# A change to a kernel

A Trainium2 kernel in Tile. Each change is traced through the code before it is run; then its result is given, and at the end why.

## The inputs

From the reference program:

~~~python
kernel_name = 'mk_flamingo_gated_d1_seqx_r4_e39b7e'
~~~

The reference program's inputs, by name, type and shape:

~~~text
x: float32 [8, 512, 256]
ctx_1024: float32 [8, 1601, 256]
g_xattn: float32 [1]
g_ffn: float32 [1]
L0_xattn_Wq: float32 [256, 256]
L0_xattn_Wk: float32 [256, 256]
L0_xattn_Wv: float32 [256, 256]
L0_xattn_Wo: float32 [256, 256]
L0_ffn_router_w: float32 [8, 256]
L0_ffn_w1: float32 [8, 256, 1024]
L0_ffn_w2: float32 [8, 1024, 256]
~~~

## The kernel

This version passes the check below.

~~~python
from contextlib import ExitStack
import concourse.bass as bass
import concourse.tile as tile
from concourse import mybir
from concourse._compat import with_exitstack
F32 = mybir.dt.float32
F32R = mybir.dt.float32r
I32 = mybir.dt.int32
U32 = mybir.dt.uint32
AF = mybir.ActivationFunctionType
ALU = mybir.AluOpType
AX = mybir.AxisListType
PS = bass.MemoryType.PSUM
DR = bass.MemoryType.DRAM
N, D, L, H, DH = 512, 256, 1601, 16, 16
E, HID = 8, 1024
NLT = 13
LP = 1602
CH = [(0, 384), (384, 384), (768, 384), (1152, 450)]
AHEAD = 3
BLK = 256
EPS = 1e-5
class Ordered:
    def __init__(self, tc, eng):
        self._tc, self._eng, self._last = tc, eng, None
    def pin(self):
        new, kind = [], self._eng.engine
        for i in reversed(self._tc.nc.cur_bb.bb.instructions):
            if i.engine == kind:
                if i.name == self._last:
                    break
                new.append(i)
            if len(new) > 24:
                break
        dep = mybir.DependencyInfo(mybir.DependencyClass.NoSync, mybir.DependencyReason.DATA)
        for i in reversed(new):
            if self._last is not None:
                self._tc.add_manual_dep(i, self._last, dep, reason="program order")
            self._last = i.name
    def __getattr__(self, name):
        f = getattr(self._eng, name)
        def g(*a, **k):
            r = f(*a, **k)
            self.pin()
            return r
        return g
@with_exitstack
def gated_xattn_moe(ctx: ExitStack, tc, x, ctxT, g1, g2, wqT, wkT, wvT, woT, rwT, w1, w2, cmat, crow, out):
    nc = tc.nc
    pe, ve, ac, po, sp = (Ordered(tc, e) for e in (nc.tensor, nc.vector, nc.scalar, nc.gpsimd, nc.sync))
    B = x.shape[0]
    T = B * N
    CAP = T
    NROW = E * CAP + BLK
    NBLK = (2 * T + E * (BLK - 1)) // BLK
    xnt = nc.dram_tensor("xn_table", (T + 128, D), F32).ap()
    lst = nc.dram_tensor("slot_list", (NROW, 2), I32).ap()
    const = ctx.enter_context(tc.tile_pool(name="const", bufs=1))
    actx = ExitStack()
    w = actx.enter_context(tc.tile_pool(name="w", bufs=1))
    dpool = actx.enter_context(tc.tile_pool(name="dscr", bufs=2, space=DR))
    cpool = actx.enter_context(tc.tile_pool(name="ctx", bufs=2))
    kstp = actx.enter_context(tc.tile_pool(name="kst", bufs=2))
    ktp = actx.enter_context(tc.tile_pool(name="kt", bufs=4))
    xp = actx.enter_context(tc.tile_pool(name="xp", bufs=1))
    sm = actx.enter_context(tc.tile_pool(name="sm", bufs=4))
    ep = actx.enter_context(tc.tile_pool(name="ep", bufs=3))
    sps = actx.enter_context(tc.tile_pool(name="sps", bufs=3, space=PS))
    avp = actx.enter_context(tc.tile_pool(name="avp", bufs=1, space=PS))
    mps = actx.enter_context(tc.tile_pool(name="mps", bufs=1, space=PS))
    XT, CT = {}, {}
    def load_x(b):
        xt = xp.tile([128, 4, D], F32, name=f"x{b}", tag="x")
        sp.dma_start(out=xt, in_=x[b].rearrange("(t p) d -> p t d", p=128))
        XT[b] = xt
    def load_ct(b, c):
        o, n = CH[c]
        ct = cpool.tile([128, 2, 450], F32, name=f"ct{b}_{c}", tag="ct")
        sp.dma_start(out=ct[:, :, 0:n], in_=ctxT[b].rearrange("(k p) l -> p k l", p=128)[:, :, o:o + n])
        CT[b, c] = ct
    ws = {}
    def load_w(nm, src, tmp=None):
        t = xp.tile([128, 2, D], F32, name="w" + nm, tag=tmp) if tmp else w.tile([128, 2, D], F32, name="w" + nm)
        sp.dma_start(out=t, in_=src.rearrange("(k p) f -> p k f", p=128))
        ws[nm] = t
    load_ct(0, 0)
    load_w("k", wkT, "an")
    load_w("v", wvT, "xnT2")
    load_ct(0, 1)
    load_x(0)
    ident = const.tile([128, 128], F32, name="ident")
    sp.dma_start(out=ident, in_=cmat[0])
    load_w("q", wqT)
    upper = const.tile([128, 128], F32, name="upper")
    sp.dma_start(out=upper, in_=cmat[1])
    rows = const.tile([128, 3, 64], F32, name="rows")
    sp.dma_start(out=rows, in_=crow)
    tg = const.tile([128, 2], F32, name="tg")
    sp.dma_start(out=tg[:, 0:1], in_=g1.rearrange("(a b) -> a b", a=1).to_broadcast([128, 1]))
    sp.dma_start(out=tg[:, 1:2], in_=g2.rearrange("(a b) -> a b", a=1).to_broadcast([128, 1]))
    load_w("o", woT)
    rw = w.tile([128, 2, E], F32, name="rw")
    sp.dma_start(out=rw, in_=rwT.rearrange("(k p) e -> p k e", p=128))
    iota8 = rows[:, 0, 0:E]
    ebase = rows[:, 1, 0:E]
    iotab = rows[:, 2, 0:NBLK]
    pidf = rows[:, 0, 63:64]
    mhalf = const.tile([128, 4], F32, name="mhalf")
    po.memset(mhalf, -0.5)
    ones = const.tile([128, 128], F32, name="ones")
    cum = const.tile([128, E], F32, name="cum")
    NV = 3
    qzs, vxs, vps = [], [], []
    for i in range(4):
        t = w.tile([128, 4, N], F32R, name=f"qz{i}")
        qzs.append(t)
    for i in range(2):
        t = w.tile([128, NLT, H, DH + 1], F32, name=f"vx{i}")
        vxs.append(t)
    for i in range(NV):
        t = w.tile([128, 4, 32], F32, name=f"vp{i}")
        vps.append(t)
    def zero_q(i):
        ve.memset(qzs[i].rearrange("p a n -> p (a n)").bitcast(F32), 0.0)
    def setup_rest():
        blank = xp.tile([128, 4, D], F32, name="blank", tag="an")
        z = blank[:, 3, :]
        po.memset(z, 0.0)
        li = blank.rearrange("p a d -> p (a d)")[:, 0:NROW // 64].bitcast(I32).rearrange("p (a c) -> p a c", c=2)
        ve.memset(li.rearrange("p a c -> p (a c)"), 0)
        ve.tensor_scalar(li[:, :, 0], li[:, :, 0], pidf, float(T), ALU.add, ALU.add)
        sp.dma_start(out=lst.rearrange("(a p) c -> p a c", p=128), in_=li)
        sp.dma_start(out=xnt[T:T + 128, :], in_=z)
        sp.dma_start(out=out[T:T + 128, :], in_=z)
    def misc(name):
        t = mps.tile([128, 512], F32, name=name, tag="misc")
        return t
    def ln_stats(src, nm):
        st = sm.tile([128, 4, 6], F32, name="st" + nm, tag="st", bufs=2)
        mv = sm.tile([128, 4, 2], F32, name="mv" + nm, tag="mv", bufs=2)
        for t in range(4):
            ve.bn_stats(st[:, t, :], src[:, t, :])
            ve.bn_aggr(mv[:, t, :], st[:, t, :])
            if t < 3:
                yield "ev", 0.4
        return mv
    def ln_apply(mv, src, dst, nm, gap=1):
        rs = sm.tile([128, 4], F32, name="rs" + nm, tag="rs", bufs=2)
        ng = sm.tile([128, 4], F32, name="nm" + nm, tag="nmn", bufs=2)
        po.tensor_scalar(rs, mv[:, :, 1], EPS, None, ALU.add)
        po.tensor_scalar(ng, mv[:, :, 0], -1.0, None, ALU.mult)
        yield "wait", gap
        po.tensor_tensor(rs, rs, mhalf, ALU.pow)
        for t in range(4):
            yield "wait", gap
            po.tensor_scalar(dst[:, t, :], src[:, t, :], ng[:, t:t + 1], rs[:, t:t + 1], ALU.add, ALU.mult)
        yield "wait", gap
    def transposed(src, dst, nm):
        for k in range(2):
            yield "pe", 0.5
            ps = misc(f"{nm}_{k}")
            for t in range(4):
                pe.transpose(ps[:, 128 * t:128 * t + 128], src[:, t, 128 * k:128 * k + 128], ident)
            yield "ev", 0.6
            ve.tensor_copy(dst[:, k, :], ps)
    class Lane:
        def __init__(self):
            self.q, self.req, self.ready, self.at = [], None, 0, -1
    posts, preps, back = Lane(), Lane(), Lane()
    lock = [None]
    def advance(lane):
        while lane.q:
            try:
                lane.req = next(lane.q[0])
                return
            except StopIteration:
                lane.q.pop(0)
                lane.req = None
    def add(lane, g):
        lane.q.append(g)
        if lane.req is None:
            advance(lane)
    evac_at = [-1]
    def fill(slot, pe_left, ev_left):
        moved = True
        while moved:
            moved = False
            for lane in ([lock[0], back] if lock[0] else [posts, preps, back]):
                if lane.req is None or lane.ready > slot:
                    continue
                kind, c = lane.req
                if kind == "wait":
                    lane.ready = slot + c
                    advance(lane)
                    moved = True
                    break
                if kind == "until":
                    if not c():
                        continue
                    advance(lane)
                    moved = True
                    break
                if kind == "pe" and pe_left >= c and evac_at[0] < slot:
                    pe_left -= c
                    advance(lane)
                    lane.at = slot
                    lock[0] = lane
                    moved = True
                    break
                if kind == "ev" and ev_left > 0 and lane.at < slot:
                    ev_left -= c
                    advance(lane)
                    if lock[0] is lane:
                        lock[0] = None
                        evac_at[0] = slot
                    moved = True
                    break
    open_splits = [0]
    def split_store(src, dst, n, dram):
        po.tensor_scalar(dst[:, 0, 0:n], src[:, 0:n], 1.0, 0.0, ALU.mult, ALU.add)
        yield "wait", 1
        po.tensor_tensor(dst[:, 1, 0:n], src[:, 0:n], dst[:, 0, 0:n].bitcast(F32), ALU.subtract)
        open_splits[0] -= 1
        yield "wait", 2
        sp.dma_start(out=dram, in_=dst[:, :, 0:n].bitcast(F32))
    def stage(b, nm, ps, n, scale, dram):
        if b == 0:
            qs = kstp.tile([128, 2, N], F32R, name="s" + nm, tag="kst")
            if scale == 1.0:
                ac.copy(qs[:, 0, 0:n], ps[:, 0:n])
                ve.tensor_tensor(qs[:, 1, 0:n], ps[:, 0:n], qs[:, 0, 0:n].bitcast(F32), ALU.subtract)
            else:
                ac.activation(qs[:, 0, 0:n], ps[:, 0:n], AF.Copy, scale=scale)
                ve.scalar_tensor_tensor(qs[:, 1, 0:n], ps[:, 0:n], scale, qs[:, 0, 0:n].bitcast(F32), ALU.mult, ALU.subtract)
            sp.dma_start(out=dram, in_=qs[:, :, 0:n].bitcast(F32))
        else:
            qr = kstp.tile([128, N], F32, name="r" + nm, tag="kraw")
            ac.activation(qr[:, 0:n], ps[:, 0:n], AF.Copy, scale=scale)
            qs = kstp.tile([128, 2, N], F32R, name="s" + nm, tag="kst")
            open_splits[0] += 1
            add(back, split_store(qr, qs, n, dram))
    def split_ct(b, c, gap):
        n = CH[c][1]
        ct = CT.pop((b, c))
        cs = cpool.tile([128, 2, 2, 450], F32R, name=f"cs{b}_{c}", tag="cs")
        if not gap:
            ac.copy(cs[:, 0, :, 0:n], ct[:, :, 0:n])
            ve.tensor_tensor(cs[:, 1, :, 0:n], ct[:, :, 0:n], cs[:, 0, :, 0:n].bitcast(F32), ALU.subtract)
        else:
            for k in range(2):
                yield "wait", gap
                po.tensor_scalar(cs[:, 0, k, 0:n], ct[:, k, 0:n], 1.0, 0.0, ALU.mult, ALU.add)
                yield "wait", gap
                po.tensor_tensor(cs[:, 1, k, 0:n], ct[:, k, 0:n], cs[:, 0, k, 0:n].bitcast(F32), ALU.subtract)
        yield "wait", gap
        CS[b, c] = cs
    CS = {}
    KD, QD = {}, {}
    def prep_q(b):
        xt = XT[b]
        yield "ev", 0.4
        mv = yield from ln_stats(xt, f"a{b}")
        yield from ln_apply(mv, xt, xt, f"a{b}", 1 if b else 0)
        xnT = xp.tile([128, 2, N], F32, name=f"xnT{b}", tag="xnT")
        yield from transposed(xt, xnT, f"tp{b}")
        qd = dpool.tile([2, D, N], F32, name=f"qd{b}", tag="qd")
        for m in range(2):
            yield "pe", 0.9
            ps = misc(f"qp{b}_{m}")
            for k in range(2):
                if k:
                    yield "pe", 0.9
                pe.matmul(ps, ws["q"][:, k, 128 * m:128 * m + 128], xnT[:, k, :], start=k == 0, stop=k == 1)
            yield "until", lambda: open_splits[0] < 2
            yield "ev", 0.5
            stage(b, f"q{b}_{m}", ps, N, -1.0 / 16.0, qd[:, 128 * m:128 * m + 128, :].rearrange("a p n -> p a n"))
        QD[b] = qd
    TERMS = ((0, 0), (0, 1), (1, 0))
    def prep_kv(b):
        kds = []
        for m in range(2):
            kd = dpool.tile([2, 128, L], F32, name=f"kd{b}_{m}", tag=f"kd{m}")
            kds.append(kd)
        vx = vxs[b % 2]
        for c, (o, n) in enumerate(CH):
            if b == 0:
                if c + 1 < len(CH) and (b, c + 1) not in CT:
                    load_ct(b, c + 1)
                drain(split_ct(b, c, 0))
            yield "until", lambda: (b, c) in CS
            cs = CS.pop((b, c))
            if b > 0 and c + 1 < len(CH):
                if c + 2 < len(CH):
                    load_ct(b, c + 2)
                add(back, split_ct(b, c + 1, 1))
            for m in range(2):
                yield "pe", 0.95
                ps = misc(f"kp{b}_{c}_{m}")
                i = 0
                for k in range(2):
                    for a, d in TERMS:
                        pe.matmul(ps[:, 0:n], ws["ks"][:, a, k, 128 * m:128 * m + 128], cs[:, d, k, 0:n], start=i == 0, stop=i == 5)
                        i += 1
                yield "until", lambda: open_splits[0] < 2
                yield "ev", 0.4
                w_ = min(n, L - o)
                stage(b, f"k{b}_{c}_{m}", ps, w_, 1.0, kds[m][:, :, o:o + w_].rearrange("a p l -> p a l"))
            lts = list(range(o // 128, (o + n - 2) // 128 + 1))
            for g in range(0, len(lts), 2):
                sub = lts[g:g + 2]
                ps = None
                for u, lt in enumerate(sub):
                    lo, r = 128 * lt - o, min(128, L - 128 * lt)
                    yield "pe", 0.7
                    if ps is None:
                        ps = misc(f"vq{b}_{lt}")
                    i = 0
                    for k in range(2):
                        for a, d in TERMS:
                            pe.matmul(ps[0:r, 256 * u:256 * u + 256], cs[:, d, k, lo:lo + r], ws["vs"][:, a, k, :], start=i == 0, stop=i == 5)
                            i += 1
                rs = [min(128, L - 128 * lt) for lt in sub]
                if len(set(rs)) == 1:
                    groups = [(0, sub[0], len(sub), rs[0])]
                else:
                    groups = [(u, lt, 1, rs[u]) for u, lt in enumerate(sub)]
                for u, lt, q, r in groups:
                    yield "ev", 0.6
                    ve.tensor_copy(vx[0:r, lt:lt + q, :, 0:DH], ps[0:r, 256 * u:256 * (u + q)].rearrange("p (s h d) -> p s h d", s=q, d=DH))
        KD[b, 0], KD[b, 1] = kds
    def prep(b):
        load_x(b)
        load_ct(b, 0)
        load_ct(b, 1)
        yield "wait", 6
        add(back, split_ct(b, 0, 1))
        yield from prep_q(b)
        yield from prep_kv(b)
    KT = {}
    def load_heads(b, hg):
        kt = ktp.tile([128, 2, L], F32R, name=f"kt{b}_{hg}", tag="kt")
        qz = qzs[hg]
        kd, qd = KD[b, hg // 2], QD[b]
        f0 = 64 * (hg % 2)
        for par in range(2):
            for r in range(4):
                p0 = 64 * par + 16 * r
                s = kd[r // 2, f0:f0 + 64, :].rearrange("(p a d) l -> a d p l", p=2, a=2)[par]
                sp.dma_start(out=kt[p0:p0 + 16, :, :].bitcast(F32), in_=s)
                s = qd[r % 2, 64 * hg:64 * hg + 64, :].rearrange("(p a d) n -> a d p n", p=2, a=2)[par]
                sp.dma_start(out=qz[p0:p0 + 16].rearrange("q (p a) n -> q a p n", a=2)[:, par].bitcast(F32), in_=s)
        KT[b, hg] = kt
    AN = {}
    open_av = [0]
    scattered = [False]
    def save_av(b, hg, a):
        avs = sm.tile([128, N], F32, name=f"avs{b}_{hg}", tag="avs", bufs=1)
        ac.copy(avs, a)
        open_av[0] += 1
        return post_hg(b, hg, avs)
    def post_hg(b, hg, avs):
        yield "wait", 1
        if hg == 0:
            an = xp.tile([128, 4, D], F32, name=f"an{b}", tag="an")
            AN[b] = an
        yield "pe", 0.5
        ps = misc(f"avt{b}_{hg}")
        for t in range(4):
            pe.transpose(ps[:, 128 * t:128 * t + 128], avs[:, 128 * t:128 * t + 128], ident)
        open_av[0] -= 1
        v = ps.rearrange("p (t j c) -> p t j c", t=4, j=4)
        yield "ev", 0.6
        rd = sm.tile([128, 4, 4], F32, name=f"rd{b}_{hg}", tag="rd", bufs=2)
        ve.reciprocal(rd, v[:, :, :, DH])
        ve.tensor_tensor(AN[b][:, :, 64 * hg:64 * hg + 64].rearrange("p t (j d) -> p t j d", d=DH), v[:, :, :, 0:DH],
                         rd.unsqueeze(3).to_broadcast([128, 4, 4, DH]), ALU.mult)
        if hg == 3:
            yield "wait", 1
            yield from post(b)
    def post(b):
        an = AN[b]
        x1 = xp.tile([128, 4, D], F32, name=f"x1{b}", tag="x1")
        sp.dma_start(out=x1, in_=x[b].rearrange("(t p) d -> p t d", p=128))
        anT = xp.tile([128, 2, N], F32, name=f"anT{b}", tag="xnT2")
        yield from transposed(an, anT, f"at{b}")
        yield "wait", 1
        for g in range(2):
            ps = None
            for i in range(2):
                t = 2 * g + i
                yield "pe", 0.9
                if ps is None:
                    ps = misc(f"op{b}_{g}")
                for k in range(2):
                    pe.matmul(ps[:, 256 * i:256 * i + 256], anT[:, k, 128 * t:128 * t + 128], ws["o"][:, k, :], start=k == 0, stop=k == 1)
            yield "ev", 0.6
            ve.scalar_tensor_tensor(x1[:, 2 * g:2 * g + 2, :].rearrange("p a d -> p (a d)"), ps, tg[:, 0:1],
                                    x1[:, 2 * g:2 * g + 2, :].rearrange("p a d -> p (a d)"), ALU.mult, ALU.add)
        yield "ev", 0.4
        mv = yield from ln_stats(x1, f"f{b}")
        sp.dma_start(out=out[N * b:N * b + N, :].rearrange("(t p) d -> p t d", p=128), in_=x1)
        xn = xp.tile([128, 4, D], F32, name=f"xm{b}", tag="an")
        yield from ln_apply(mv, x1, xn, f"f{b}")
        sp.dma_start(out=xnt[N * b:N * b + N, :].rearrange("(t p) d -> p t d", p=128), in_=xn)
        xnT = xp.tile([128, 2, N], F32, name=f"xmT{b}", tag="xnT2")
        yield from transposed(xn, xnT, f"xt{b}")
        yield "wait", 1
        yield "pe", 0.9
        ps = misc(f"lg{b}")
        for t in range(4):
            for k in range(2):
                pe.matmul(ps[:, E * t:E * t + E], xnT[:, k, 128 * t:128 * t + 128], rw[:, k, :], start=k == 0, stop=k == 1)
        yield "ev", 0.1
        lg = sm.tile([128, 4, E], F32, name=f"lgs{b}", tag="lg", bufs=1)
        ve.tensor_copy(lg.rearrange("p t e -> p (t e)"), ps[:, 0:4 * E])
        yield "ev", 0.6
        mx = sm.tile([128, 4, 8], F32, name=f"mx{b}", tag="mx", bufs=1)
        ix = sm.tile([128, 4, 8], U32, name=f"ix{b}", tag="ix", bufs=1)
        for t in range(4):
            ve.max(mx[:, t, :], lg[:, t, :])
            ve.max_index(ix[:, t, :], mx[:, t, :], lg[:, t, :])
        ee = sm.tile([128, 4], F32, name=f"ee{b}", tag="ee", bufs=2)
        po.tensor_tensor(ee, mx[:, :, 1], mx[:, :, 0], ALU.subtract)
        yield "ev", 0.4
        ixf = sm.tile([128, 2, 4], F32, name=f"ixf{b}", tag="ixf", bufs=2)
        ve.tensor_copy(ixf, ix[:, :, 0:2].rearrange("p t k -> p k t"))
        oh = sm.tile([128, 2, 4, E], F32, name=f"oh{b}", tag="oh", bufs=1)
        for k in range(2):
            ve.tensor_tensor(oh[:, k], iota8.unsqueeze(1).to_broadcast([128, 4, E]),
                             ixf[:, k, :].unsqueeze(2).to_broadcast([128, 4, E]), ALU.is_equal)
        ac.activation(ee, ee, AF.Exp)
        wt = sm.tile([128, 2, 4], F32, name=f"wt{b}", tag="wt", bufs=2)
        po.tensor_scalar(wt[:, 0, :], ee, 1.0, None, ALU.add)
        ms = sm.tile([128, 4, E], F32, name=f"ms{b}", tag="ms", bufs=1)
        po.tensor_tensor(ms, oh[:, 0], oh[:, 1], ALU.add)
        cs = sm.tile([128, 4, E], F32, name=f"cs{b}", tag="cs", bufs=1)
        for t in range(4):
            po.tensor_copy(cs[:, t, :], cum)
            po.tensor_tensor(cum, cum, ms[:, t, :], ALU.add)
        yield "wait", 2
        yield "pe", 0.9
        ps = misc(f"rk{b}")
        for t in range(4):
            pe.matmul(ps[:, E * t:E * t + E], upper, ms[:, t, :], start=True, stop=False)
            pe.matmul(ps[:, E * t:E * t + E], ones, cs[:, t, :], start=False, stop=True)
        yield "ev", 0.3
        rk = sm.tile([128, 4, E], F32, name=f"rks{b}", tag="rk", bufs=1)
        ve.tensor_tensor(rk, ps[:, 0:4 * E].rearrange("p (t e) -> p t e", e=E), ebase.unsqueeze(1).to_broadcast([128, 4, E]), ALU.add)
        ve.reciprocal(wt[:, 0, :], wt[:, 0, :])
        for k in range(2):
            po.tensor_tensor(oh[:, k], oh[:, k], rk, ALU.mult)
        yield "wait", 1
        yield "ev", 0.3
        df = sm.tile([128, 2, 4], F32, name=f"df{b}", tag="df", bufs=2)
        ve.tensor_reduce(df, oh, AX.X, ALU.add)
        di = sm.tile([128, 8], I32, name=f"di{b}", tag="di", bufs=2)
        ve.tensor_copy(di, df.rearrange("p k t -> p (k t)"))
        po.tensor_tensor(wt[:, 1, :], ee, wt[:, 0, :], ALU.mult)
        en = sm.tile([128, 8, 2], I32, name=f"en{b}", tag="en", bufs=2)
        po.tensor_scalar(en[:, :, 1].bitcast(F32), wt.rearrange("p k t -> p (k t)"), tg[:, 1:2], None, ALU.mult)
        for t in range(4):
            po.tensor_scalar(en[:, t::4, 0], pidf.to_broadcast([128, 2]), float(N * b + 128 * t), None, ALU.add)
        for i in range(8):
            yield "wait", 2
            sc = po.indirect_dma_start(out=lst, out_offset=bass.IndirectOffsetOnAxis(di[:, i:i + 1], 0),
                                       in_=en[:, i, :], in_offset=None, bounds_check=NROW - 1, oob_is_err=False)
            if scattered[0]:
                tc.declare_no_dep(sc.ins, group="slots", reason="every row of the list is written by one scatter")
            tc.add_to_no_dep_group("slots", sc.ins)
            scattered[0] = True
    def drain(g):
        for _ in g:
            pass
    for nm in ("k", "v"):
        t = w.tile([128, 2, 2, D], F32R, name=f"w{nm}s")
        ac.copy(t[:, 0], ws[nm])
        ve.tensor_tensor(t[:, 1], ws[nm], t[:, 0].bitcast(F32), ALU.subtract)
        ws[nm + "s"] = t
    for t in vps:
        po.memset(t.rearrange("p a n -> p (a n)"), 0.0)
    for t in vxs:
        po.memset(t[:, :, :, DH], 1.0)
    po.memset(cum, 0.0)
    po.memset(ones, 1.0)
    ac.activation(tg, tg, AF.Tanh)
    zero_q(0)
    drain(prep_q(0))
    zero_q(1)
    drain(prep_kv(0))
    load_heads(0, 0)
    load_heads(0, 1)
    zero_q(2)
    zero_q(3)
    load_heads(0, 2)
    load_heads(0, 3)
    setup_rest()
    its = [(b, hg, lt) for b in range(B) for hg in range(4) for lt in range(NLT)]
    NP = 2 * len(its)
    S, ET, RC, NM = {}, {}, {}, {}
    av = [None]
    todo = [(b, hg) for b in range(1, B) for hg in range(4)]
    s_done = set()
    def rows_of(lt):
        return min(128, L - 128 * lt)
    def emit_s(p):
        if p >= NP:
            return
        b, hg, lt = its[p // 2]
        pr = p % 2
        r = rows_of(lt)
        s = sps.tile([128, 2, N], F32, name=f"s{p}", tag="s")
        S[p] = s
        for h in range(2):
            pe.matmul(s[0:r, h, :], KT[b, hg][:, pr, 128 * lt:128 * lt + r], qzs[hg][:, 2 * pr + h, :], start=True, stop=True)
        if lt == NLT - 1 and pr == 1:
            s_done.add((b, hg))
    def emit_max(p):
        if p >= NP:
            return
        r = rows_of(its[p // 2][2])
        nm = sm.tile([128, 2], F32, name=f"nm{p}", tag="nm")
        ve.tensor_reduce(nm[0:r], S[p][0:r], AX.X, ALU.min)
        NM[p] = nm
    def emit_av(it):
        b, hg, lt = its[it]
        r = rows_of(lt)
        if lt == 0:
            a = avp.tile([128, N], F32, name=f"av{it}", tag="av")
            av[0] = a
        e = ET.pop(it)
        for j in range(4):
            pe.matmul(av[0][32 * j:32 * j + 32, :], vps[it % NV][0:r, j, :], e[0:r, j, :], start=lt == 0, stop=lt == NLT - 1)
    for p in range(AHEAD):
        emit_s(p)
    emit_max(0)
    emit_max(1)
    ended = None
    for p in range(NP):
        if p % 104 == 104 - AHEAD - 8 and p + 104 < NP:
            q = p
            if preps.req: print("FORCE", p, posts.req, preps.req, len(preps.q))
            while preps.req or back.req:
                fill(q, 9.0, 9.0)
                q += 1
        it, pr = p // 2, p % 2
        b, hg, lt = its[it]
        r = rows_of(lt)
        emit_max(p + 2)
        if pr == 0:
            e = ep.tile([128, 4, N], F32, name=f"e{it}", tag="e")
            ET[it] = e
            rc = sm.tile([128, 4], F32, name=f"rc{it}", tag="rc")
            RC[it] = rc
        s, nm = S.pop(p), NM.pop(p)
        rc = RC[it]
        for h in range(2):
            j = 2 * pr + h
            ac.activation(ET[it][0:r, j, :], s[0:r, h, :], AF.Exp, bias=nm[0:r, h:h + 1], scale=-1.0, accum_out=rc[0:r, j:j + 1])
        if pr == 1:
            ve.reciprocal(rc[0:r], rc[0:r])
            po.tensor_tensor(vps[it % NV][0:r, :, 0:DH + 1], vxs[b % 2][0:r, lt, 4 * hg:4 * hg + 4, :],
                             rc[0:r].unsqueeze(2).to_broadcast([r, 4, DH + 1]), ALU.mult)
        if ended is not None:
            q = p
            while open_av[0]:
                fill(q, 9.0, 9.0)
                q += 1
            add(posts, save_av(*ended))
            ended = None
        emit_s(p + AHEAD)
        if pr == 0 and it > 0:
            emit_av(it - 1)
            if lt == 0:
                ended = (*its[it - 1][:2], av[0])
        if hg == 0 and lt == 1 and pr == 0 and b + 1 < B:
            add(preps, prep(b + 1))
        fill(p, 0.95 if pr == 1 else 0.0, 0.6)
        while todo:
            b2, h2 = todo[0]
            if (b2 > 0 and (b2 - 1, h2) not in s_done) or (b2, h2 // 2) not in KD or b2 not in QD:
                break
            todo.pop(0)
            print("load", p, b2, h2)
            load_heads(b2, h2)
    emit_av(len(its) - 1)
    add(posts, save_av(*its[-1][:2], av[0]))
    p = NP
    while posts.req or preps.req or back.req:
        fill(p, 9.0, 9.0)
        p += 1
    actx.close()
    fctx = ExitStack()
    fc = fctx.enter_context(tc.tile_pool(name="fc", bufs=1))
    wp = fctx.enter_context(tc.tile_pool(name="fw", bufs=2))
    fp = fctx.enter_context(tc.tile_pool(name="fp", bufs=2))
    tps = fctx.enter_context(tc.tile_pool(name="tps", bufs=2, space=PS))
    hps = fctx.enter_context(tc.tile_pool(name="hps", bufs=3, space=PS))
    yps = fctx.enter_context(tc.tile_pool(name="yps", bufs=2, space=PS))
    ps = tps.tile([128, 512], F32, name="cnt", tag="t")
    pe.matmul(ps[:, 0:E], ones, cum, start=True, stop=True)
    ci = fc.tile([128, E], I32, name="ci")
    ve.tensor_scalar(ci, ps[:, 0:E], float(BLK - 1), None, ALU.add)
    ve.tensor_scalar(ci, ci, 8, None, ALU.arith_shift_right)
    nb = fc.tile([128, E], F32, name="nb")
    ve.tensor_copy(nb, ci)
    cb = fc.tile([128, E], F32, name="cb")
    ve.tensor_copy(cb[:, 0:1], nb[:, 0:1])
    for e in range(1, E):
        ve.tensor_tensor(cb[:, e:e + 1], cb[:, e - 1:e], nb[:, e:e + 1], ALU.add)
    be = fc.tile([128, NBLK], F32, name="be")
    bs = fc.tile([128, NBLK], F32, name="bs")
    tmp = fc.tile([128, NBLK], F32, name="tmp")
    ve.memset(be, 0.0)
    ve.memset(bs, 0.0)
    for e in range(E):
        ve.tensor_scalar(tmp, iotab, cb[:, e:e + 1], None, ALU.is_ge)
        ve.tensor_tensor(be, be, tmp, ALU.add)
        ve.scalar_tensor_tensor(bs, tmp, nb[:, e:e + 1], bs, ALU.mult, ALU.add)
    ve.tensor_tensor(bs, iotab, bs, ALU.subtract)
    ve.tensor_scalar(bs, bs, float(BLK), None, ALU.mult)
    ve.scalar_tensor_tensor(bs, be, float(CAP), bs, ALU.mult, ALU.add)
    bi = fc.tile([128, 2, NBLK], I32, name="bi")
    ve.tensor_scalar(bi[:, 0, :], bs, float(E * CAP), None, ALU.min)
    ve.tensor_scalar(bi[:, 1, :], be, float(E - 1), None, ALU.min)
    IDS, XR, XS, WA, WB, WAS, WBS, HS = {}, {}, {}, {}, {}, {}, {}, {}
    def reg(j, i, top):
        v = nc.sync.value_load(bi[0:1, j, i:i + 1], min_val=0, max_val=top)
        sp.pin()
        return v
    def load_ids(i):
        if i < NBLK:
            t = fp.tile([128, 2, 2], I32, name=f"ids{i}", tag="ids", bufs=6)
            sp.dma_start(out=t, in_=lst[bass.DynSlice(reg(0, i, E * CAP), BLK), :].rearrange("(s p) c -> p s c", p=128))
            IDS[i] = t
    def load_wa(i):
        if i < NBLK:
            t = wp.tile([128, 2, HID], F32, name=f"wa{i}", tag="wa")
            sp.dma_start(out=t, in_=w1[bass.DynSlice(reg(1, i, E - 1), 1), :, :].rearrange("o (k p) h -> p (o k) h", p=128))
            WA[i] = t
    def load_wb(i):
        if i < NBLK:
            t = wp.tile([128, 8, D], F32, name=f"wb{i}", tag="wb")
            sp.dma_start(out=t, in_=w2[bass.DynSlice(reg(1, i, E - 1), 1), :, :].rearrange("o (k p) h -> p (o k) h", p=128))
            WB[i] = t
    def gather(i):
        if i < NBLK:
            t = fp.tile([128, 2, D], F32, name=f"xr{i}", tag="xr", bufs=3)
            for s in range(2):
                po.indirect_dma_start(out=t[:, s, :], out_offset=None, in_=xnt, in_offset=bass.IndirectOffsetOnAxis(IDS[i][:, s, 0:1], 0),
                                      bounds_check=T + 127, oob_is_err=False)
            XR[i] = t
    def split_w(raw, out_, i, j, nm):
        if i >= NBLK:
            return
        if j == 0:
            t = wp.tile([128, 2, 2048], F32R, name=f"{nm}{i}", tag=nm)
            out_[i] = t
        src = raw[i].rearrange("p a b -> p (a b)")[:, 512 * j:512 * j + 512]
        dst = out_[i][:, :, 512 * j:512 * j + 512]
        ac.copy(dst[:, 0, :], src)
        ve.tensor_tensor(dst[:, 1, :], src, dst[:, 0, :].bitcast(F32), ALU.subtract)
        if j == 3:
            del raw[i]
    def xpose(i):
        if i >= NBLK:
            return
        xr = XR.pop(i)
        ps = tps.tile([128, 512], F32, name=f"xps{i}", tag="t")
        for k in range(2):
            for s in range(2):
                pe.transpose(ps[:, 256 * k + 128 * s:256 * k + 128 * s + 128], xr[:, s, 128 * k:128 * k + 128], ident)
        xs = fp.tile([128, 2, 2, BLK], F32R, name=f"xs{i}", tag="xs")
        ac.copy(xs[:, 0].rearrange("p k n -> p (k n)"), ps)
        ve.tensor_tensor(xs[:, 1].rearrange("p k n -> p (k n)"), ps, xs[:, 0].rearrange("p k n -> p (k n)").bitcast(F32), ALU.subtract)
        XS[i] = xs
    def gemm1(i, g):
        if i >= NBLK:
            return
        if g == 0:
            t = fp.tile([128, 2, 8, BLK], F32R, name=f"hs{i}", tag="hs")
            HS[i] = t
        xs, wa, hs = XS[i], WAS[i].rearrange("p a (k h) -> p a k h", k=2), HS[i]
        ps = hps.tile([128, 2, BLK], F32, name=f"hp{i}_{g}", tag="h")
        for u in range(2):
            m = 2 * g + u
            n = 0
            for k in range(2):
                for a, c in TERMS:
                    pe.matmul(ps[:, u, :], wa[:, a, k, 128 * m:128 * m + 128], xs[:, c, k, :], start=n == 0, stop=n == 5)
                    n += 1
        gl = fp.tile([128, 2, BLK], F32, name=f"gl{i}_{g}", tag="gl", bufs=3)
        ac.activation(gl, ps, AF.Gelu)
        ac.copy(hs[:, 0, 2 * g:2 * g + 2, :], gl)
        ve.tensor_tensor(hs[:, 1, 2 * g:2 * g + 2, :], gl, hs[:, 0, 2 * g:2 * g + 2, :].bitcast(F32), ALU.subtract)
        if g == 3:
            del XS[i], WAS[i]
    def gemm2(i, s):
        hs, wb = HS[i], WBS[i].rearrange("p a (k c) -> p a k c", k=8)
        ps = yps.tile([128, D], F32, name=f"yp{i}_{s}", tag="y")
        n = 0
        for k in range(8):
            for a, c in TERMS:
                pe.matmul(ps, hs[:, a, k, 128 * s:128 * s + 128], wb[:, c, k, :], start=n == 0, stop=n == 23)
                n += 1
        return ps
    def put(i, s, ps):
        ids = IDS[i]
        ys = fp.tile([128, D], F32, name=f"ys{i}_{s}", tag="ys", bufs=4)
        ve.tensor_scalar(ys, ps, ids[:, s, 1:2].bitcast(F32), None, ALU.mult)
        po.indirect_dma_start(out=out, out_offset=bass.IndirectOffsetOnAxis(ids[:, s, 0:1], 0), in_=ys, in_offset=None,
                              bounds_check=T + 127, oob_is_err=True, compute_op=ALU.add)
    for i in range(4):
        load_ids(i)
        if i < 3:
            load_wa(i) if i < 2 else None
        if i < 2:
            load_wb(i)
    for i in range(3):
        gather(i)
    for j in range(4):
        split_w(WA, WAS, 0, j, "was")
    load_wa(2)
    xpose(0)
    for g in range(4):
        gemm1(0, g)
        split_w(WA, WAS, 1, g, "was")
    xpose(1)
    for j in range(4):
        split_w(WB, WBS, 0, j, "wbs")
    for i in range(NBLK):
        load_ids(i + 4)
        load_wa(i + 3)
        load_wb(i + 2)
        gather(i + 3)
        for g in range(4):
            gemm1(i + 1, g)
            split_w(WA, WAS, i + 2, g, "was")
        xpose(i + 2)
        p0 = gemm2(i, 0)
        for j in range(3):
            split_w(WB, WBS, i + 1, j, "wbs")
        put(i, 0, p0)
        p1 = gemm2(i, 1)
        split_w(WB, WBS, i + 1, 3, "wbs")
        put(i, 1, p1)
        del HS[i], WBS[i]
    fctx.close()
_INS = ["x", "ctx_1024", "g_xattn", "g_ffn", "L0_xattn_Wq", "L0_xattn_Wk", "L0_xattn_Wv", "L0_xattn_Wo", "L0_ffn_router_w", "L0_ffn_w1", "L0_ffn_w2"]
def _layout(inputs):
    import numpy as np
    c = np.ascontiguousarray
    B = inputs["x"].shape[0]
    a = {
        "x": c(inputs["x"]),
        "ctxT": c(np.pad(np.transpose(inputs["ctx_1024"], (0, 2, 1)), ((0, 0), (0, 0), (0, LP - L)))),
        "g1": c(inputs["g_xattn"]),
        "g2": c(inputs["g_ffn"]),
        "wqT": c(np.transpose(inputs["L0_xattn_Wq"])),
        "wkT": c(np.transpose(inputs["L0_xattn_Wk"])),
        "wvT": c(np.transpose(inputs["L0_xattn_Wv"])),
        "woT": c(np.transpose(inputs["L0_xattn_Wo"])),
        "rwT": c(np.transpose(inputs["L0_ffn_router_w"])),
        "w1": c(inputs["L0_ffn_w1"]),
        "w2": c(inputs["L0_ffn_w2"]),
    }
    cm = np.zeros((2, 128, 128), np.float32)
    cm[0] = np.eye(128)
    cm[1] = np.triu(np.ones((128, 128)), 1)
    cr = np.zeros((128, 3, 64), np.float32)
    cr[:, 0, 0:E] = np.arange(E)
    cr[:, 0, 63] = np.arange(128)
    cr[:, 1, 0:E] = np.arange(E) * (B * N)
    cr[:, 2, :] = np.arange(64)
    a["cmat"], a["crow"] = cm, cr
    return a
def kernel(**inputs):
    import numpy as np
    import concourse.bacc as bacc
    from concourse.bass_utils import run_bass_kernel_spmd
    arrays = _layout({k: np.asarray(inputs[k]) for k in _INS})
    B = arrays["x"].shape[0]
    nc = bacc.Bacc("TRN2", target_bir_lowering=False, num_devices=1)
    args = [nc.dram_tensor(k, a.shape, mybir.dt.from_np(a.dtype), kind="ExternalInput").ap() for k, a in arrays.items()]
    o = nc.dram_tensor("out", (B * N + 128, D), F32, kind="ExternalOutput").ap()
    with tile.TileContext(nc) as tc:
        gated_xattn_moe(tc, *args, o)
    r = run_bass_kernel_spmd(nc, [arrays], core_ids=[0])
    return r.results[0]["out"][:B * N].reshape(B, N, D)
~~~

## The check

Each version is built for the chip and then run in the instruction-level simulator with its race detector on. The run must end, and the outputs must be finite and agree with the reference within bounds. A version can fail by a data race, a semaphore race, a deadlock, NaN or inf, wrong values, a read of memory that it has not written, or a refusal by the build. The simulator fills memory that was never written with NaN and refuses most reads of bytes that still belong to an earlier tile. Tile gives a tile its slot at its first write; tiles of one tag take their slots in the order in which the code first writes them, while other ready work may be reordered; a deadlock over slots is found when the kernel is built. The race detector takes semaphore waits and drains, with what follows from them, as order. Queue order serves between TensorE's matmuls and transposes, except in the row-tile case below; on another engine it does not order a compute instruction's write after an earlier compute instruction's read, whatever the distance. It also counts as data races, when nothing orders them, two engines on one PSUM bank and 32-partition quadrant, reads included; two matmuls from different row tiles of one tiling mode into one bank and quadrant; and two Pool instructions in which different Q7 cores both read or both write the same 16 partitions, the cores being counted from each operand's start partition. A wait on an engine's compute instruction covers its earlier compute instructions. Most reads of SBUF or PSUM bytes last written under another tensor's name are refused, padding included.

## Change 1, to the kernel above

~~~diff
--- before.py
+++ after.py
@@ -140,9 +140,10 @@
         mv = sm.tile([128, 4, 2], F32, name="mv" + nm, tag="mv", bufs=2)
         for t in range(4):
             ve.bn_stats(st[:, t, :], src[:, t, :])
-            ve.bn_aggr(mv[:, t, :], st[:, t, :])
-            if t < 3:
-                yield "ev", 0.4
+            if t:
+                ve.bn_aggr(mv[:, t - 1, :], st[:, t - 1, :])
+            yield "ev", 0.4
+        ve.bn_aggr(mv[:, 3, :], st[:, 3, :])
         return mv
     def ln_apply(mv, src, dst, nm, gap=1):
         rs = sm.tile([128, 4], F32, name="rs" + nm, tag="rs", bufs=2)
@@ -181,7 +182,9 @@
         if lane.req is None:
             advance(lane)
     evac_at = [-1]
-    def fill(slot, pe_left, ev_left):
+    dve = [0.0]
+    def fill(slot, pe_left, ev_rate):
+        dve[0] = min(dve[0] + ev_rate, 0.6)
         moved = True
         while moved:
             moved = False
@@ -207,8 +210,9 @@
                     lock[0] = lane
                     moved = True
                     break
-                if kind == "ev" and ev_left > 0 and lane.at < slot:
-                    ev_left -= c
+                if kind in ("ev", "ea") and (kind == "ea" or dve[0] > 0) and lane.at < slot:
+                    if kind == "ev":
+                        dve[0] -= c
                     advance(lane)
                     if lock[0] is lane:
                         lock[0] = None
@@ -272,7 +276,7 @@
                     yield "pe", 0.9
                 pe.matmul(ps, ws["q"][:, k, 128 * m:128 * m + 128], xnT[:, k, :], start=k == 0, stop=k == 1)
             yield "until", lambda: open_splits[0] < 2
-            yield "ev", 0.5
+            yield "ea", 0.5
             stage(b, f"q{b}_{m}", ps, N, -1.0 / 16.0, qd[:, 128 * m:128 * m + 128, :].rearrange("a p n -> p a n"))
         QD[b] = qd
     TERMS = ((0, 0), (0, 1), (1, 0))
@@ -302,7 +306,7 @@
                         pe.matmul(ps[:, 0:n], ws["ks"][:, a, k, 128 * m:128 * m + 128], cs[:, d, k, 0:n], start=i == 0, stop=i == 5)
                         i += 1
                 yield "until", lambda: open_splits[0] < 2
-                yield "ev", 0.4
+                yield "ea", 0.4
                 w_ = min(n, L - o)
                 stage(b, f"k{b}_{c}_{m}", ps, w_, 1.0, kds[m][:, :, o:o + w_].rearrange("a p l -> p a l"))
             lts = list(range(o // 128, (o + n - 2) // 128 + 1))
@@ -329,13 +333,19 @@
                     ve.tensor_copy(vx[0:r, lt:lt + q, :, 0:DH], ps[0:r, 256 * u:256 * (u + q)].rearrange("p (s h d) -> p s h d", s=q, d=DH))
         KD[b, 0], KD[b, 1] = kds
     def prep(b):
-        load_x(b)
-        load_ct(b, 0)
-        load_ct(b, 1)
-        yield "wait", 6
+        if (b, 0) not in CT:
+            load_x(b)
+            load_ct(b, 0)
+            load_ct(b, 1)
+            yield "wait", 12
         add(back, split_ct(b, 0, 1))
         yield from prep_q(b)
+        if b + 1 < B:
+            load_x(b + 1)
         yield from prep_kv(b)
+        if b + 1 < B:
+            load_ct(b + 1, 0)
+            load_ct(b + 1, 1)
     KT = {}
     def load_heads(b, hg):
         kt = ktp.tile([128, 2, L], F32R, name=f"kt{b}_{hg}", tag="kt")
@@ -574,7 +584,7 @@
                 ended = (*its[it - 1][:2], av[0])
         if hg == 0 and lt == 1 and pr == 0 and b + 1 < B:
             add(preps, prep(b + 1))
-        fill(p, 0.95 if pr == 1 else 0.0, 0.6)
+        fill(p, 0.95 if pr == 1 else 0.0, 0.22)
         while todo:
             b2, h2 = todo[0]
             if (b2 > 0 and (b2 - 1, h2) not in s_done) or (b2, h2 // 2) not in KD or b2 not in QD:
~~~

### Trace

**Step 1. The hunks.**
- `ln_stats`: each `bn_aggr` trails its `bn_stats` by one, and there are four "ev" yields where there were three. Tags `st`, `mv`.
- `fill`: a carried DVE credit `dve[0]`, capped at 0.6, replaces the per-call `ev_left`.
- The grant test: a new kind "ea" needs no credit.
- `prep_q` and `prep_kv`: the `stage` requests become "ea".
- `prep`: the first wait is 12, and x and ct of the next batch load early (tags `x` and `ct`).
- The main loop: the rate is 0.22 per slot, not 0.6. This can move every use of the single `misc` PSUM slot (`mps`, `bufs=1`) that `fill` grants.

**Step 2. Does `ln_stats` still fill every `mv` row?** Rows 0, 1 and 2 are aggregated at t=1, 2, 3, and row 3 after the loop. `ln_apply` is reached only after `return mv`. All four rows are written from written `st` rows.

**Step 3. Can the early loads meet live tiles?** `load_x(b + 1)` is emitted after `prep_q(b)`, whose transposes are the last readers of `XT[b]`; tag `x` has one slot and its readers precede the new write. `load_ct(b + 1, 0)` and `load_ct(b + 1, 1)` follow `prep_kv(b)`, which has popped every `CS[b, c]`, so all four `split_ct` reads are already emitted. For b=1, `(1, 0) not in CT` holds, so the loads run there. For b=2 the keys exist and x is already loaded. Closed.

**Step 4. Can `fill` spin for ever?** A call with 9.0 lifts the credit to 0.6, and a debt is at most 0.6, so a positive credit returns at once. "until" depends on the `back` lane, which is served even under a lock. The Python loops end.

**Step 5. Which tiles in `misc` are evacuated by two grants?** A "pe" grant sets `lock[0] = lane`; the first "ev" or "ea" grant executes `lock[0] = None`. Most users finish reading `ps` in one grant. The exception is in `prep_kv`: chunk 3 has o=1152, n=450, so `lts` is 9 to 12, with pairs [9,10] and [11,12]. Rows for 11 and 12 are 128 and 65, so `groups` has two entries, and each does its own `yield "ev", 0.6`. The lock drops after the first copy while `ps` still awaits the second. The question is whether another lane can take `misc` in that gap. The order in `fill` is `[posts, preps, back]`, so a waiting post goes first.

**Step 6. Hand run over batch 0, front part.** `prep(1)` is added at p=2; the wait of 12 gives ready=14. Credit is 0.6.
- Slot 14: two "ev" grants, credit 0.2 then -0.2. Slot 15: 0.02, grant, -0.38. Slot 17: 0.06, grant, -0.34. Slot 19: 0.10, grant, -0.30. That is all five.
- `ln_apply` has six waits of 1, slots 19 to 24. "pe" is possible only at odd slots (0.95 if pr == 1).
- Slot 25 transposes k=0; 26 ev. `ended` is set at p=26, and the post for hg 0 joins at 27 with its "wait", ready 28. Slot 27 gives preps k=1; 28 ev.
- Slot 29 posts "pe", 30 posts "ev" (0.28 to -0.32).
- Slots 31, 33 for q m=0, 34 "ea"; 35, 37 for m=1, 38 "ea".

**Step 7. Middle of the run.** Chunk 0: k at 39 and 41, evacuated at 40 and 42; V at 43, 45, copy 46; V at 47, copy 48 (0.44 to -0.16). `split_ct(1, 1)` starts in `back` at 41 after q's store and sets `CS` at 45, before 48.
Chunk 1: k at 49, 51; V at 53, 55, copy 56. The hg 1 post joined at 53 and takes 57 and 58. V at 59, copy 60 (0.28 to -0.32). `CS[1, 2]` is set at about 56, in time.
Chunk 2: k at 61, 63; V at 65, 67, copy 68; V at 69, copy 70. `CS[1, 3]` is set at about 67, and `open_splits` is below 2 at each test.
Chunk 3: k at 71, 73, evacuated at 72, 74; V lt 9 at 75, lt 10 at 77, copy 78, credit 0.6 to 0.

**Step 8. The last pair.** it=39 begins at p=78, so `ended` holds (0, 2) and the post joins at p=79. Its "wait" is granted there, ready 80, next request "pe". In the same slot preps gets "pe" for lt 11 (`evac_at` is 78) and locks. Slot 81 gives lt 12. At slot 82 the credit is back at 0.6; the first copy takes it to 0.0, `lock[0]` becomes None and `evac_at` is 82. The second request fails `dve[0] > 0`.
Slot 83: pe_left is 0.95, 82 < 83, and posts stands first. `kind == "pe"` is granted and `lock[0] = posts`. `misc("avt0_2")` is written by `pe.transpose` while the lt 12 copy is not yet emitted. Preps is now shut out by `[lock[0], back]`. Slot 84 grants the post's "ev" (`ve.reciprocal(rd, ...)`), and only afterwards does preps emit its second `ve.tensor_copy`.

**Step 9. Could reordering save it?** `avt0_2` gets its slot at its first write, and tag `misc` has one slot, held by `vq1_11` until its last reader, the lt 12 copy. `Ordered.pin` chains all VectorE instructions in program order, so that copy follows `ve.reciprocal(rd, ...)`, which reads `avt0_2`. The transposes wait for the slot, the reciprocal for the transposes, the copy for the reciprocal, and the slot for the copy. A pinned `emit_max` call between also needs scores that PE pins behind those transposes. The cycle is closed.

**Step 10. Does a small slip in the count matter?** The post is pending from slot 80, and preps holds the lock from 79 to 82. The copy at 82 always spends 0.6 of a credit capped at 0.6, so the second copy must miss that slot, and the next slot is odd. The interleaving is fixed in Python.

**Step 11. Weighing.** Steps 2 to 4 close; legality of operands is unchanged. The two-grant evacuation meets a waiting post at slot 83 on every build with B of at least 2, so the forecast is a slot deadlock over `misc`, found at build time.

Verdict before the run: it deadlocks (chance of passing: 5 in 100).

### Result

The version deadlocked.

~~~text
DeadlockException: Deadlock detected!
Tile avt0_2_1712 (needed by I-1713, InstMatmult from kernel.py::43) is waiting for a slot of tag 'misc' of pool 'mps' (bufs=1); all of that tag's slots are held by vq1_11_1653.
Tile kt1_3_1965 (needed by I-1966, InstDMACopy from kernel.py::43) is waiting for a slot of tag 'kt' of pool 'kt' (bufs=4); all of that tag's slots are held by kt0_3_445, kt1_0_1747, kt1_1_1764, kt1_2_1781.
If the tiles on a line above must be live at the same time, raise bufs= for their tag or give some of them another tag.
  line 795, in kernel: with tile.TileContext(nc) as tc:
~~~

## Trying a fix

Step 8 found the fault: the chunk 3 tile `vq1_11_1653` holds the sole `misc` slot while `avt0_2_1712` at `I-1713` waits, its last copy coming too late. The `kt` line follows: `kt0_3_445` still has later TensorE readers. One grant must cover both copies.

~~~diff
--- before.py
+++ after.py
@@ -329,6 +329,6 @@
                 else:
                     groups = [(u, lt, 1, rs[u]) for u, lt in enumerate(sub)]
+                yield "ev", 0.6
                 for u, lt, q, r in groups:
-                    yield "ev", 0.6
                     ve.tensor_copy(vx[0:r, lt:lt + q, :, 0:DH], ps[0:r, 256 * u:256 * (u + q)].rearrange("p (s h d) -> p s h d", s=q, d=DH))
         KD[b, 0], KD[b, 1] = kds
~~~

Both copies of the pair 11, 12 are now emitted before `lock[0]` is cleared, so the waiting post finds every read of `misc` already in the program. The other `misc` users read in one grant. The charge is 0.6 for 512 columns, so the debt bound stands. Later batches shift their grants, and the early `x` and `ct` loads run there for the first time, but each waits only on instructions emitted earlier. A hidden second fault looks unlikely. Chance of passing: 88 in 100.

The patched version passed the check.

The run confirms that one grant for both copies lets the version build and pass; the patched version was not run on a chip. It cures the fault. What it gives up is one separate 0.6 charge and the gap between the copies; `fill` could instead keep the lock until the last read. The forecast's "run there for the first time" is false: with B above 2, `prep(1)` already emits `load_x(2)`, at about slot 38, and `load_ct(2, 0)` and `load_ct(2, 1)` after its last copy.

## Why change 1 failed

The rule that decides the case comes from the code and the message: a tag's slot frees only after its tile's last access, here a read. With the engines pinned in program order, every read of a one-slot tile must therefore be emitted before any instruction on the reader's engine that waits, directly or through another engine, for the tag's next tile.

The passing kernel has the same two grants. There its faster schedule protected it: with wait 6 and 0.6 per slot, the copies likely fall at slots 72 and 73, before the post joins at 79 (hand count, not run).

On a chip. The build stops while the instructions are being ordered, so no program exists and nothing reaches a chip.

The trace in hindsight. No recount overturned the forecast. Step 8 decided it, on the two-entry `groups` of step 5. The recount gives the same credits (0.6 to 0.0 at slot 82, 0.44 at 84) and places the second copy at 85. The message's pair of tiles bears out the holder and the waiter of steps 8 and 9; the slots and the pins rest on the code. Between the post's reciprocal and that copy also stands `emit_max(87)`, whose scores are pinned behind the transposes, so step 9's cycle is closed twice. The trace did not foresee the message's line on tag `kt`. The patched version passed with the change's rates and early loads kept.

To carry over. When a change retimes a hand-written scheduler over a one-slot PSUM tag whose reading engine is pinned in program order, check for every tile that the lock is held until its last read has been emitted, above all where an evacuation takes two grants.
